# A change to a kernel

A Trainium2 kernel in raw Bass. Each change is traced through the code before it is run; then its result is given, and at the end why.

## The inputs

From the reference program:

~~~python
kernel_name = 'mk_seq_preln_d1_jaxref_r8_d3a063'
~~~

The reference program's inputs, by name, type and shape:

~~~text
L0_attn_hidden_states: float32 [16, 256, 128]
L0_attn_attn_norm_w: float32 [128]
L0_attn_Wq: float32 [128, 64]
L0_attn_Wk: float32 [128, 64]
L0_attn_Wv: float32 [128, 128]
L0_attn_Wg: float32 [128, 128]
L0_attn_Wgk1: float32 [128, 16]
L0_attn_Wgk2: float32 [16, 64]
L0_attn_bgk2: float32 [64]
L0_attn_gnorm_w: float32 [32]
L0_attn_Wo: float32 [128, 128]
L0_attn_mlp_norm_w: float32 [128]
L0_attn_W_gate: float32 [128, 352]
L0_attn_W_up: float32 [128, 352]
L0_attn_W_down: float32 [352, 128]
L0_ffn_ew: float32 [6, 3]
L0_ffn_act_w: float32 [6]
L0_ffn_We: float32 [20, 128, 128]
L0_ffn_be: float32 [20, 128]
L0_ffn_Wq: float32 [6, 128, 128]
L0_ffn_Wk: float32 [6, 128, 128]
L0_ffn_Wv: float32 [6, 128, 128]
L0_ffn_Wo: float32 [6, 128, 128]
L0_ffn_ln_g: float32 [128]
L0_ffn_ln_b: float32 [128]
~~~

## The kernel

This version passes the check below. Parts that the changes do not touch are left out, as marked.

~~~python
from contextlib import ExitStack
import numpy as np
import concourse.bass as bass
from concourse import mybir
ALU = mybir.AluOpType
ACT = mybir.ActivationFunctionType
AX_X = mybir.AxisListType.X
F32 = mybir.dt.float32
F32R = mybir.dt.float32r
U32 = mybir.dt.uint32
P = 128
D = 128
BATCH, T = 16, 256
TILES = BATCH * T // P
LN_EPS, RMS_EPS, FFN_LN_EPS = 1e-5, 1e-6, 1e-6
GH, DK, DV, CHUNK = 4, 16, 32, 64
QK = GH * DK
GATE_NORM = 16.0
RANK = 16
MLP = 352
MT = 3
MROWS = [128, 128, MLP - 256]
TPI = 4
TOK = TPI * P
ITERS = TILES // TPI
BPI = TOK // T
NODES, MAX_PREV, EDGES = 6, 5, 20
H, DH = 8, 16
PAIRS = H // 2
KT = T // P
LIVE = 4
STEPS = NODES * LIVE
GROUPS = BATCH // LIVE
GCOL = 4
VW = 32
PARTS = 3
ROWS = PARTS * 32
UNITS = PAIRS * KT
AT = dict(pv1=2, qk=8, rawT=11, v=14, ctxT=14, proj=17, pv0=23, a_raw=5, a_qk=11, a_v=23, a_ctxT=14, a_node=23, d_ctx=11, f0=23, a_f=5)
S_LEAD, MAX_LEAD, EXP_LEAD = 3, 2, 1
PROBS = 2
PE_SWAP = 0
SBANK = (0, 1, 7)
ACT_UNITS = (1, 3, 6)
STACK_DMAS = PARTS * 3
def graph():
    out, at = [], 0
    for c in range(NODES):
        n = min(c + 1, MAX_PREV)
        s = c - n
        out.append(dict(e=(at + n - 1, at, at + n // 2), src=(c - 1, s, s + n // 2)))
        at += n
    return out
GRAPH = graph()
LOGS = "natural_log_exp_and_others"
GATE_BANK, UP_BANK = (6, 7, 6), (6, 7, 7)
class Event:
    def __init__(self, sem, place, events):
        self.sem, self.place, self.events = sem, place, events
    def at(self, n):
        return n * self.events + self.place
C_ID, C_CUM, C_MASK, C_MEAN, C_HEAD, C_STATE, C_END = 0, 128, 256, 768, 896, 900, 1028
def constants():
    c = np.zeros((P, C_END), np.float32)
    i = np.arange(P)
    c[:, C_ID:C_ID + P] = np.eye(P)
    causal = (i[:, None] <= i[None, :]) & (i[:, None] // CHUNK == i[None, :] // CHUNK)
    c[:, C_CUM:C_CUM + P] = causal
    c[:, C_MASK:C_MASK + GH * P] = np.tile(causal, (1, GH))
    c[:, C_MEAN:C_MEAN + P] = (i[:, None] // DV == i[None, :] // DV) / DV
    r = np.arange(QK)
    c[:QK, C_HEAD:C_HEAD + GH] = r[:, None] // DK == np.arange(GH)[None, :]
    c[:QK, C_STATE:C_STATE + P] = r[:, None] // DK == i[None, :] // DV
    return c
def build(nc, a, consts, out):
    ds = bass.ds
    with ExitStack() as ctx:
        def sb(name, shape, dt=F32):
            return ctx.enter_context(nc.sbuf_tensor(name, shape, dt))
        def sem(name):
            return ctx.enter_context(nc.semaphore(name))
        bank = [ctx.enter_context(nc.psum_tensor(f"bank{n}", [P, 512], F32)) for n in range(8)]
        def quads(n):
            return bank[n][:, :].rearrange("p (t d) -> p t d", t=4)
# ... lines 85 to 92 left out
        xT = sb("xT", [P, TILES * P])
# ... lines 94 to 100 left out
        one_col = sb("one_col", [P, 1])
        cols = sb("cols", [P, 3])
        w_res = sb("w_res", [P, NODES, D])
        w_fold = sb("w_fold", [P, NODES, 3, D])
        w_out = sb("w_out", [P, NODES, D])
        bcol = sb("bcol", [P, NODES, 3])
        nb5 = sb("nb5", [P, D])
        lng = sb("lng", [P, 2, D])
        scal = sb("scal", [P, NODES * 4])
        kz = [sb(f"kz{b}", [ROWS, H, T], F32R) for b in range(LIVE)]
        qs = [sb(f"qs{b}", [ROWS, PAIRS, T], F32R) for b in range(LIVE)]
        hl = [sb(f"hl{n}", [P, 2, 2 * T], F32R) for n in range(2)]
        parts = nc.dram_tensor("parts", (LIVE, P, 2, 2 * T), F32, kind="Internal").ap()
        UW = 16900
        region = sb("region", [P, UW])
        def carver():
            at = [0]
            def carve(*dims, rows=P):
                n = int(np.prod(dims))
                v = region[0:rows, at[0]:at[0] + n]
                at[0] += n
                assert at[0] <= UW, at[0]
                if len(dims) == 2:
                    v = v.rearrange("p (a b) -> p a b", a=dims[0])
                elif len(dims) == 3:
                    v = v.rearrange("p (a b c) -> p a b c", a=dims[0], b=dims[1])
                return v
            return carve, at
        carve, _ = carver()
# ... lines 130 to 171 left out
        carve, at = carver()
        at[0] = 0
# ... lines 174 to 176 left out
        weT = carve(2, 3 * D)
        be_rows = carve(D, rows=EDGES)
        beT = carve(EDGES)
        bprod = carve(NODES, 4)
        wgk1 = carve(RANK)
        wgk1T = carve(P, rows=RANK)
        wgk2 = carve(QK, rows=RANK)
        nb5w = carve(D)
        carve, _ = carver()
        x0T = carve(LIVE, T)
        node = carve(LIVE, NODES - 1, T)
        vaug = [carve(KT, H * VW) for _ in range(LIVE)]
        prob = [carve(2, T) for _ in range(PROBS)]
        probT = carve(H, KT * T)
        raw = carve(2 * T)
        rec = carve(KT * H)
        ctxc = carve(KT, D)
        qk = [carve(2 * T) for _ in range(2)]
        ctxT = [carve(T) for _ in range(2)]
        mx = [carve(UNITS, 2) for _ in range(2)]
        fy = carve(KT, D)
        fst = carve(KT, 6)
        fmv = carve(KT)
        fsm = carve(3, KT)
        fve = carve(KT)
        fr = carve(KT)
        frt = carve(3, KT)
        def names(text):
            return {n: sem(n) for n in text.split()}
        def chain(name, events):
            one, events = sem(name), events.split()
            return {e: Event(one, k + 1, len(events)) for k, e in enumerate(events)}
        L = names("x_in const_in wa_in gk_in wo_in mlp_in cols_in nodew_in scal_in ln_in")
        S = names("wz_ok wa_ok wfirst_ok we_t we_c fold_ps fold_ok be_t be_c "
                  "bias_w w_out_ok am0 eps_ok one_ok zero_ok prep_a prep_d")
        A = names("xn_ok h_ok hT_ps hT_ok z_ps b_ps eb_ok q_ps k_ps qe_ok ke_ok qbd_ok "
# ... lines 213 to 215 left out
        B = names("qk_ps v_ps2 qk_ok hi_ok lo_ok vals_ok s_ps max_ok exp_ok pT_ps pT_act pT_dve pv_ok "
# ... lines 217 to 229 left out
        stored = [sem(f"stored{n}") for n in range(2)]
        stacked = [sem(f"stacked{b}") for b in range(LIVE)]
        x0_in = [sem(f"x0_in{b}") for b in range(LIVE)]
        x_d = a["L0_attn_hidden_states"].rearrange("b t d -> (b t) d").rearrange("(n p) d -> p n d", p=P)
        out_d = out.rearrange("b t d -> (b t) d").rearrange("(n t p) d -> n p t d", t=KT, p=P)
        def col(v):
            return v.rearrange("(d a) -> d a", a=1)
        def slots(eng, body):
            for n in range(-1, 3):
                body(*(m if m >= 0 else None for m in (n + 1, n, n - 1, n - 2)))
            with eng.Fori(3, ITERS - 1) as n:
                body(n + 1, n, n - 1, n - 2)
            for n in range(ITERS - 1, ITERS + 2):
                body(*(m if m < ITERS else None for m in (n + 1, n, n - 1, n - 2)))
        LAST = STEPS * GROUPS
        def node_slots(eng, body, tail=4):
            def run(base, m):
                def step(off):
                    k = m - off
                    if isinstance(base, int):
                        n = base * STEPS + k
                        if n < 0 or n >= LAST:
                            return None
                        return Step(n // STEPS, n % STEPS)
                    return Step(base + k // STEPS, k % STEPS)
                body(step)
            for m in range(tail):
                run(0, m)
            with eng.Fori(0, GROUPS - 1) as i:
                for m in range(tail, tail + STEPS):
                    run(i, m)
            for m in range(tail, tail + STEPS):
                run(GROUPS - 1, m)
        class Step:
            def __init__(self, it, m):
                self.it, self.m, self.c, self.b = it, m, m // LIVE, m % LIVE
                self.n2 = m % 2
            def count(self, per=1, plus=0):
                return self.it * (STEPS * per) + (self.m * per + plus)
            def number(self):
                return self.count()
            def nodes(self):
                return self.it * ((NODES - 1) * LIVE) + min(self.m + 1, (NODES - 1) * LIVE)
            def finals(self):
                return self.it * LIVE + max(0, self.m + 1 - (NODES - 1) * LIVE)
            def back(self, k):
                if self.m >= k:
                    return Step(self.it, self.m - k)
                if isinstance(self.it, int) and self.it == 0:
                    return None
                return Step(self.it - 1, self.m - k + STEPS)
            def stacks(self):
                return self.it * (16 * STACK_DMAS * NODES) + 16 * STACK_DMAS * (self.c + 1)
        def ahead(step, u):
            return step(2 - u // UNITS), u % UNITS
        def score_bank(s, u):
            return bank[SBANK[(s.m * UNITS + u) % len(SBANK)]]
        def copy_unit(eng, x, u):
            pr, qt = u // KT, u % KT
            eng.wait_ge(B["pT_ps"], x.count(UNITS, u + 1))
            last = x.back(1)
            if last is not None and u in (0, 1, UNITS // 2, UNITS // 2 + 1):
                eng.wait_ge(B["pv_ok"], last.count(2, 2 * u // UNITS + 1))
            to = probT[:, 2 * pr:2 * pr + 2, :].rearrange("p h (k q) -> p h k q", k=KT)[:, :, :, qt * P:(qt + 1) * P]
            src = bank[2 + u % 2][:, :].rearrange("p (h k q) -> p h k q", h=2, k=KT)
            if u in ACT_UNITS:
                eng.activation(to, src, ACT.Copy).then_inc(B["pT_act"], 1)
            else:
                eng.tensor_copy(to, src).then_inc(B["pT_dve"], 1)
        def copies(s, upto, eng):
            mine = [u for u in range(UNITS) if (u in ACT_UNITS) == (eng == "act")]
            return s.count(len(mine), sum(u < upto for u in mine))
        def update(bb, c):
            at = (bb * 2 + c // 2) * D
            return bank[[3, 1][c % 2]][0:QK, at:at + D]
        block = ctx.enter_context(nc.Block())
        @block.sync
        def _(sp):
# ... lines 308 to 326 left out
            def phase(step):
                s = step(0)
                if s is None:
                    return
                if isinstance(s.it, int) and s.it == 0 and s.m < LIVE:
                    sp.wait_ge(S["zero_ok"], s.b + 1)
                sp.wait_ge(B["lo_ok"], s.count(1, 1))
                sp.dma_start(parts[s.b], hl[s.n2][:, :, :].bitcast(F32)).then_inc(stored[s.n2], 16)
                sp.wait_ge(stored[s.n2], s.it * (16 * STEPS // 2) + 16 * (s.m // 2 + 1))
                for blk in range(PARTS):
                    kp, qp = blk % 2, blk // 2
                    rows = blk * 32
                    for odd in range(2):
                        src = parts[s.b, :, kp, 0:T].rearrange("(j s r) t -> s r j t", j=PAIRS, s=2)[odd]
                        sp.dma_start(kz[s.b][rows + 16 * odd:rows + 16 * odd + 16, odd::2, :].bitcast(F32), src)\
                            .then_inc(stacked[s.b], 16)
                    src = parts[s.b, :, qp, T:2 * T].rearrange("(j r) t -> r j t", j=PAIRS)
                    sp.dma_start(qs[s.b][rows:rows + 32, :, :].bitcast(F32), src).then_inc(stacked[s.b], 16)
            node_slots(sp, phase)
        @block.gpsimd
        def _(pool):
# ... lines 348 to 353 left out
            pool.memset(eps_col[:, :], RMS_EPS).then_inc(S["eps_ok"], 1)
            pool.memset(one_col[:, :], 1.0).then_inc(S["one_ok"], 1)
            pool.wait_ge(S["prep_a"], 1)
            pool.wait_ge(S["prep_d"], 1)
            pool.memset(am, 0.0).then_inc(S["am0"], 1)
            def first(f, i, k, j):
# ... lines 360 to 363 left out
                if i is not None:
                    if k is not None:
                        pool.wait_ge(A["x2_ok"].sem, A["x2_ok"].at(k))
                    pool.wait_ge(A["h_ok"], i + 1)
                    pool.tensor_tensor(xn, hh, xs.unsqueeze(2).to_broadcast([P, TPI, D]), ALU.mult).then_inc(A["xn_ok"], 1)
                if k is not None:
                    pool.wait_ge(A["rstd2_ok"].sem, A["rstd2_ok"].at(k))
                    pool.tensor_tensor(nn, x2, rr2.unsqueeze(2).to_broadcast([P, TPI, D]), ALU.mult).then_inc(A["n_ok"], 1)
                if k is not None:
                    tiles = xall[:, ds(TPI * k, TPI), :]
                    pool.tensor_tensor(tiles, x2, tiles, ALU.add).then_inc(A["res_ok"], 1)
            slots(pool, first)
            pool.wait_ge(A["xT_ok"], ITERS)
            for b in range(LIVE):
                v = vaug[b].rearrange("p k (h w) -> p k h w", w=VW)
                pool.memset(v[:, :, :, DH + 1:], 0.0)
                pool.memset(v[:, :, :, DH:DH + 1], 1.0).then_inc(B["vones"], 1)
            pool.memset(fy, 0.0).then_inc(B["fy_free"], 1)
            for b in range(LIVE):
                pool.dma_start(x0T[:, b, :], xT[:, T * b:T * b + T]).then_inc(x0_in[b], 16)
            def phase(step):
                z = step(4)
                if z is not None and z.c < NODES - 1:
                    z = None
                if z is not None:
                    f = z.it * LIVE + z.b
                    tiles = xall[:, ds(f * KT, KT), :]
                    pool.wait_ge(B["fbn"].sem, B["fbn"].at(f))
                    pool.tensor_tensor(fsm[:, 0, :], fst[:, :, 1], fst[:, :, 4], ALU.add)
                    pool.tensor_tensor(fsm[:, 1, :], fst[:, :, 1], fst[:, :, 4], ALU.subtract)
                    pool.tensor_tensor(fsm[:, 2, :], fst[:, :, 2], fst[:, :, 5], ALU.add).then_inc(B["fsm"].sem, 1)
                    pool.wait_ge(B["fsm"].sem, B["fsm"].at(f))
                    pool.tensor_tensor(fsm[:, 1, :], fsm[:, 1, :], fsm[:, 1, :], ALU.mult)
                    pool.tensor_scalar(fmv, fsm[:, 0, :], 0.5, None, ALU.mult)
                    pool.tensor_scalar(fsm[:, 2, :], fsm[:, 2, :], 4.0 / D, 4.0 * FFN_LN_EPS, ALU.mult, ALU.add).then_inc(B["fsd"].sem, 1)
                    pool.wait_ge(B["fsd"].sem, B["fsd"].at(f))
                    pool.tensor_tensor(fve, fsm[:, 2, :], fsm[:, 1, :], ALU.add).then_inc(B["fve_ok"].sem, 1)
                    pool.wait_ge(B["fra"].sem, B["fra"].at(f))
                    pool.tensor_tensor(frt[:, 0, :], fr, fr, ALU.mult)
                    pool.tensor_scalar(frt[:, 1, :], fr, 1.5, None, ALU.mult)
                    pool.tensor_scalar(frt[:, 2, :], fve, -0.125, None, ALU.mult).then_inc(B["frb"].sem, 1)
                    pool.wait_ge(B["frb"].sem, B["frb"].at(f))
                    pool.tensor_tensor(frt[:, 0, :], frt[:, 0, :], frt[:, 2, :], ALU.mult).then_inc(B["frc"].sem, 1)
                    pool.wait_ge(B["frc"].sem, B["frc"].at(f))
                    pool.tensor_tensor(frt[:, 0, :], frt[:, 0, :], fr, ALU.mult).then_inc(B["frd"].sem, 1)
                    pool.wait_ge(B["frd"].sem, B["frd"].at(f))
                    pool.tensor_tensor(fr, frt[:, 0, :], frt[:, 1, :], ALU.add).then_inc(B["fr_ok"].sem, 1)
                    pool.wait_ge(B["fr_ok"].sem, B["fr_ok"].at(f))
                    pool.tensor_tensor(fy, fy, fmv.unsqueeze(2).to_broadcast([P, KT, D]), ALU.subtract).then_inc(B["fc_ok"].sem, 1)
                    pool.wait_ge(B["fc_ok"].sem, B["fc_ok"].at(f))
                    pool.tensor_tensor(fy, fy, fr.unsqueeze(2).to_broadcast([P, KT, D]), ALU.mult).then_inc(B["fyn_ok"].sem, 1)
                s = step(0)
                if s is not None:
                    pool.wait_ge(B["qk_ok"], s.count(1, 1))
                    old = s.back(2)
                    if old is not None:
                        pool.wait_ge(stored[s.n2], old.it * (16 * STEPS // 2) + 16 * (old.m // 2 + 1))
                    pool.tensor_tensor(hl[s.n2][:, 0, :], qk[s.n2], one_col[:, :].to_broadcast([P, 2 * T]), ALU.mult)\
                        .then_inc(B["hi_ok"], 1)
                    pool.wait_ge(B["hi_ok"], s.count(1, 1))
                    pool.tensor_tensor(hl[s.n2][:, 1, :], qk[s.n2], hl[s.n2][:, 0, :].bitcast(F32), ALU.subtract)\
                        .then_inc(B["lo_ok"], 1)
                s = step(1)
                if s is not None and s.c == NODES - 1:
                    pool.wait_ge(B["qk_ps"], s.count(1, 1))
                    if not (isinstance(s.it, int) and s.it == GROUPS - 1):
                        pool.dma_start(x0T[:, s.b, :], xT[:, ds((s.it + 1) * (LIVE * T) + s.b * T, T)])\
                            .then_inc(x0_in[s.b], 16)
                if z is not None:
                    pool.wait_ge(B["fyn_ok"].sem, B["fyn_ok"].at(f))
                    pool.tensor_tensor(fy, fy, lng[:, 0:1, :].to_broadcast([P, KT, D]), ALU.mult).then_inc(B["fg_ok"].sem, 1)
                    pool.wait_ge(B["fg_ok"].sem, B["fg_ok"].at(f))
                    pool.tensor_tensor(fy, fy, lng[:, 1:2, :].to_broadcast([P, KT, D]), ALU.add).then_inc(B["fb_ok"].sem, 1)
                    pool.wait_ge(B["fb_ok"].sem, B["fb_ok"].at(f))
                    pool.tensor_tensor(tiles, fy, tiles, ALU.add).then_inc(B["fy_free"], 1)
                    pool.wait_ge(B["fy_free"], f + 2)
                    pool.dma_start(out_d[f], tiles).then_inc(B["out_stored"], 16)
            pool.wait_ge(L["ln_in"], 32)
            pool.wait_ge(S["one_ok"], 1)
            node_slots(pool, phase)
            pool.wait_ge(B["out_stored"], 16 * BATCH)
        @block.scalar
        def _(act):
            act.dma_start(wgk1, a["L0_attn_Wgk1"]).then_inc(L["gk_in"], 16)
            act.dma_start(wgk2, a["L0_attn_Wgk2"]).then_inc(L["gk_in"], 16)
            act.dma_start(bgk[:, :], a["L0_attn_bgk2"].partition_broadcast(P)).then_inc(L["gk_in"], 16)
            act.dma_start(we_raw, a["L0_ffn_We"].rearrange("e d n -> d e n")).then_inc(L["nodew_in"], 16)
            for j, w in enumerate(("Wq", "Wk", "Wv")):
# ... lines 452 to 465 left out
            def first(f, i, k, j):
# ... lines 467 to 472 left out
                    act.activation(keT, bank[2][:, 0:TPI * QK].rearrange("p (t k) -> p t k", t=TPI), ACT.Copy).then_inc(A["keT_ok"], 1)
                if k is not None:
                    act.wait_ge(A["x2_ok"].sem, A["x2_ok"].at(k))
                    for t in range(TPI):
                        n = act.activation(nn[:, t, :], x2[:, t, :], ACT.Square, accum_out=ss[:, t:t + 1])
                    n.then_inc(A["ss_ok"].sem, 1)
                    inverse_root(ve2, rr2, k, "ve2_ok", "r2l", "r2a")
                if f is not None:
                    inverse_root(ve, rr, f, "ve_ok", "rl", "ra")
                if j is not None:
                    gate_tanh(j, 0)
                    gate_tanh(j, 1)
                if i is not None:
                    act.wait_ge(A["g_ps"], i + 1)
                    act.activation(sg, bank[0][:, :], ACT.Tanh, scale=0.5).then_inc(A["eg_ok"], 1)
                if j is not None:
                    gate_tanh(j, 2)
                if k is not None:
                    act.wait_ge(A["nT_ps"], k + 1)
# ... lines 492 to 498 left out
                if f is not None:
                    act.wait_ge(A["za_ok"].sem, A["za_ok"].at(f))
                    act.activation(za, za, ACT.Exp).then_inc(A["e_ok"].sem, 1)
                    act.wait_ge(A["e_ok"].sem, A["e_ok"].at(f))
                    act.activation(za, za, ACT.Ln, bias=1.0).then_inc(A["l_ok"].sem, 1)
                if i is not None:
                    act.wait_ge(A["o_ps"].sem, A["o_ps"].at(i))
# ... lines 506 to 510 left out
                if i is not None:
                    act.wait_ge(S["eps_ok"], 1)
                    act.wait_ge(A["ms_ps"].sem, A["ms_ps"].at(i))
                    act.activation(sq, bank[5][:, :], ACT.Ln, bias=eps_col[:, 0:1]).then_inc(A["msl_ok"].sem, 1)
                    act.wait_ge(A["msl_ok"].sem, A["msl_ok"].at(i))
                    act.activation(sq, sq, ACT.Exp, scale=-0.5).then_inc(A["rstd_ok"].sem, 1)
# ... lines 517 to 521 left out
                    act.activation(vsb, quads(4), ACT.Copy).then_inc(A["v_ok"], 1)
                if j is not None:
                    act.wait_ge(A["xT_ps"], j + 1)
                    act.activation(xT[:, ds(j * TOK, TOK)], bank[7][:, :], ACT.Copy).then_inc(A["xT_ok"], 1)
            def inverse_root(v, r, n, ready, log, done, sems=A, scale=1.0):
                act.wait_ge(sems[ready].sem, sems[ready].at(n))
                act.activation(r, v, ACT.Ln, scale=scale).then_inc(sems[log].sem, 1)
                act.wait_ge(sems[log].sem, sems[log].at(n))
                act.activation(r, r, ACT.Exp, scale=-0.5).then_inc(sems[done].sem, 1)
            def gate_tanh(j, m):
                act.wait_ge(A["gate_ps"], j * MT + m + 1)
                if m == 2:
                    act.wait_ge(A["hid_ok"], j * MT + m - 1)
                act.activation(eg[0:MROWS[m], m % 2, :], bank[GATE_BANK[m]][0:MROWS[m], :], ACT.Tanh, scale=0.5).then_inc(A["eg2_ok"], 1)
            slots(act, first)
            act.preload_act_table_set(LOGS)
            def phase(step):
                s, x, d, z = step(0), step(2), step(3), step(4)
                def others(at):
                    if at == AT["a_raw"] and d is not None:
                        act.wait_ge(B["pv_ok"], d.count(2, 2))
                        last = d.back(1)
                        if last is not None:
                            act.wait_ge(B["rawT_ps"].sem, B["rawT_ps"].at(last.number()))
                        act.activation(raw, bank[4 + d.n2][:, :], ACT.Copy).then_inc(B["raw_ok"].sem, 1)
                    if at == AT["a_qk"] and s is not None:
                        act.wait_ge(B["qk_ps"], s.count(1, 1))
                        old = s.back(2)
                        if old is not None:
                            act.wait_ge(B["lo_ok"], old.count(1, 1))
                        act.activation(qk[s.n2][:, 0:T], bank[6][:, 0:T], ACT.Identity, bias=bcol[:, s.c, 1:2])
                        act.activation(qk[s.n2][:, T:2 * T], bank[6][:, T:2 * T], ACT.Identity, bias=bcol[:, s.c, 0:1])\
                            .then_inc(B["qk_ok"], 1)
                    if at == AT["a_v"] and s is not None:
                        act.wait_ge(B["v_ps2"], s.count(1, 1))
                        if isinstance(s.it, int) and s.it == 0 and s.m < LIVE:
                            act.wait_ge(B["vones"], s.b + 1)
                        v = vaug[s.b].rearrange("p k (h w) -> p k h w", w=VW)
                        act.activation(v[:, :, :, 0:DH], bank[6][:, 0:T].rearrange("p (k h d) -> p k h d", k=KT, h=H),
                                       ACT.Copy).then_inc(B["vals_ok"], 1)
                    if at == AT["a_ctxT"] and d is not None:
                        act.wait_ge(B["ctxT_ps"].sem, B["ctxT_ps"].at(d.number()))
                        act.activation(ctxT[d.n2], bank[4 + d.n2][:, 0:T], ACT.Copy).then_inc(B["ctxT_ok"].sem, 1)
                    if at == AT["a_node"] and d is not None and d.c < NODES - 1:
                        act.wait_ge(B["node_ps"].sem, B["node_ps"].at(d.number()))
                        act.activation(node[:, d.b, d.c, :], bank[4 + d.n2][:, T:2 * T], ACT.Identity, bias=bcol[:, d.c, 2:3])\
                            .then_inc(B["node_ok"], 1)
                    if at == AT["a_f"] and z is not None and z.c == NODES - 1:
                        inverse_root(fve, fr, z.it * LIVE + z.b, "fve_ok", "frl", "fra", B, 0.25)
                for u in range(UNITS):
                    others(3 * u)
                    exps(*ahead(step, u + EXP_LEAD))
                    others(3 * u + 1)
                    if x is not None and u in ACT_UNITS:
                        copy_unit(act, x, u)
                    others(3 * u + 2)
            def exps(s, u):
                if s is None:
                    return
                act.wait_ge(B["max_ok"], s.count(UNITS, u + 1))
                back = s.count(UNITS, u - PROBS + 1)
                if not (isinstance(back, int) and back < 1):
                    act.wait_ge(B["pT_ps"], back)
                for k in range(2):
                    i = act.activation(prob[u % PROBS][:, k, :], score_bank(s, u)[:, k * T:(k + 1) * T], ACT.Exp, bias=mx[s.n2][:, u, k:k + 1])
                i.then_inc(B["exp_ok"], 1)
            node_slots(act, phase)
        @block.vector
        def _(dve):
            def scale_q(c):
                return scal[:, 3 * c:3 * c + 1]
# ... lines 593 to 632 left out
            dve.wait_ge(S["bias_w"], 1)
            dve.tensor_tensor(bcol[:, :, 2:3], bcol[:, :, 2:3], bprod[:, :, 3:4], ALU.add).then_inc(S["bias_f"].sem, 1)
            dve.wait_ge(S["bias_f"].sem, S["bias_f"].at(0))
            dve.tensor_copy(nb5w, bcol[:, NODES - 1, 2:3].to_broadcast([P, D])).then_inc(S["nb_b"].sem, 1)
            dve.wait_ge(S["nb_ps"].sem, S["nb_ps"].at(0))
            dve.tensor_copy(nb5[:, :], bank[6][:, 256:256 + D]).then_inc(S["prep_d"], 1)
            dve.wait_ge(S["prep_a"], 1)
            def first(f, i, k, j):
# ... lines 641 to 721 left out
                if f is not None:
                    dve.wait_ge(A["z_ps"], f + 1)
                    zps = bank[1][:, 0:TPI * QK].rearrange("p (t k) -> p t k", t=TPI)
                    dve.tensor_tensor(zb, zps, bgk[:, :].unsqueeze(1).to_broadcast([P, TPI, QK]), ALU.add).then_inc(A["zb_ok"].sem, 1)
                    dve.wait_ge(A["zb_ok"].sem, A["zb_ok"].at(f))
                    dve.scalar_tensor_tensor(za, zb, -1.0, zb, ALU.mult, ALU.min).then_inc(A["za_ok"].sem, 1)
# ... lines 728 to 731 left out
                if f is not None:
                    dve.wait_ge(A["l_ok"].sem, A["l_ok"].at(f))
                    dve.scalar_tensor_tensor(gl, zb, 0.0, za, ALU.min, ALU.subtract).then_inc(A["gl_ok"].sem, 1)
                if j is not None:
                    newton(dve, ve3, rr3, rt3, j, "r3a", "r3b", "r3c", "rstd3_ok")
# ... lines 737 to 741 left out
            def moments(stats, mv, t, n, got, first, second, done, A=A):
                dve.wait_ge(A[got].sem, A[got].at(n))
                dve.tensor_tensor(t[:, 0, :], stats[:, :, 1], stats[:, :, 4], ALU.add)
                dve.tensor_tensor(t[:, 1, :], stats[:, :, 1], stats[:, :, 4], ALU.subtract)
                dve.tensor_tensor(t[:, 2, :], stats[:, :, 2], stats[:, :, 5], ALU.add).then_inc(A[first].sem, 1)
                dve.wait_ge(A[first].sem, A[first].at(n))
                dve.tensor_scalar(mv[:, 0, :], t[:, 0, :], 0.5, None, ALU.mult)
                dve.scalar_tensor_tensor(t[:, 1, :], t[:, 1, :], 0.25, t[:, 1, :], ALU.mult, ALU.mult).then_inc(A[second].sem, 1)
                dve.wait_ge(A[second].sem, A[second].at(n))
                dve.scalar_tensor_tensor(mv[:, 1, :], t[:, 2, :], 1.0 / D, t[:, 1, :], ALU.mult, ALU.add).then_inc(A[done].sem, 1)
            def newton(eng, v, r, t, n, first, second, third, done, A=A):
                eng.wait_ge(A[first].sem, A[first].at(n))
                eng.tensor_tensor(t, r, r, ALU.mult).then_inc(A[second].sem, 1)
                eng.wait_ge(A[second].sem, A[second].at(n))
                eng.scalar_tensor_tensor(t, t, -0.5, v, ALU.mult, ALU.mult).then_inc(A[third].sem, 1)
                eng.wait_ge(A[third].sem, A[third].at(n))
                eng.scalar_tensor_tensor(r, t, 1.5, r, ALU.add, ALU.mult).then_inc(A[done].sem, 1)
            def ends(bb, c):
                at = bb * T + (c + 1) * CHUNK - 1
                return ebq[:, at:at + 1]
            def silu_gate(j, m):
                n = MROWS[m]
                dve.wait_ge(A["eg2_ok"], j * MT + m + 1)
                dve.scalar_tensor_tensor(eg[0:n, m % 2, :], eg[0:n, m % 2, :], 1.0, bank[GATE_BANK[m]][0:n, :], ALU.add, ALU.mult)\
                    .then_inc(A["si_ok"], 1)
            def times_up(j, m):
                n = MROWS[m]
                dve.wait_ge(A["up_ps"], j * MT + m + 1)
                dve.wait_ge(A["si_ok"], j * MT + m + 1)
                dve.tensor_tensor(hid[0:n, m, :], bank[UP_BANK[m]][0:n, :], eg[0:n, m % 2, :], ALU.mult).then_inc(A["hid_ok"], 1)
            def scores(i, t):
                dve.wait_ge(S["am0"], 1)
                dve.wait_ge(a_ps[t], i + 1)
                dve.copy_predicated(am[:, t, :], causal, bank[[4, 2][t % 2]][:, :]).then_inc(A["am_ok"], 1)
            slots(dve, first)
            def phase(step):
                s, x, d = step(0), step(2), step(3)
                def others(at):
                    if at == AT["d_ctx"] and d is not None:
                        dve.wait_ge(B["rawT_ps"].sem, B["rawT_ps"].at(d.number()))
                        t = bank[4 + d.n2][:, :].rearrange("p (a w) -> p a w", w=VW)
                        dve.reciprocal(rec, t[:, :, DH]).then_inc(B["rec_ok"].sem, 1)
                        last = d.back(1)
                        if last is not None:
                            dve.wait_ge(B["ctxT_ps"].sem, B["ctxT_ps"].at(last.number()))
                        dve.wait_ge(B["rec_ok"].sem, B["rec_ok"].at(d.number()))
                        dve.tensor_tensor(ctxc.rearrange("p t (h d) -> p (t h) d", h=H), t[:, :, 0:DH],
                                          rec.unsqueeze(2).to_broadcast([P, KT * H, DH]), ALU.mult).then_inc(B["ctxc_ok"].sem, 1)
                    if d is not None and d.c == NODES - 1:
                        f = d.it * LIVE + d.b
                        if at == AT["f0"]:
                            dve.wait_ge(B["node_ps"].sem, B["node_ps"].at(d.number()))
                            dve.wait_ge(B["fy_free"], f + 1)
                            dve.tensor_tensor(fy, bank[4 + d.n2][:, T:2 * T].rearrange("p (t d) -> p t d", t=KT),
                                              nb5[:, :].unsqueeze(1).to_broadcast([P, KT, D]), ALU.add).then_inc(B["fin_read"].sem, 1)
                            dve.wait_ge(B["fin_read"].sem, B["fin_read"].at(f))
                            for t in range(KT):
                                k = dve.bn_stats(fst[:, t, :], fy[:, t, :])
                            k.then_inc(B["fbn"].sem, 1)
                for u in range(UNITS):
                    others(3 * u)
                    maxes(*ahead(step, u + MAX_LEAD))
                    others(3 * u + 1)
                    if x is not None and u not in ACT_UNITS:
                        copy_unit(dve, x, u)
                    others(3 * u + 2)
            def maxes(s, u):
                if s is None:
                    return
                dve.wait_ge(B["s_ps"], s.count(UNITS, u + 1))
                dve.tensor_reduce(mx[s.n2][:, u, :], score_bank(s, u)[:, :].rearrange("p (h k) -> p h k", h=2), AX_X, ALU.max,
                                  negate=True).then_inc(B["max_ok"], 1)
            node_slots(dve, phase)
        @block.tensor
        def _(pe):
            def mm(o, w, x, start=True, stop=True, skip=False):
                return pe.matmul(o, w, x, start=start, stop=stop, skip_group_check=skip)
            pe.wait_ge(L["const_in"], 16)
            pe.wait_ge(L["gk_in"], 48)
            pe.transpose(bank[6][0:RANK, 0:P], wgk1, ident).then_inc(S["gk1_t"].sem, 1)
            pe.wait_ge(S["gk1_c"].sem, S["gk1_c"].at(0))
            mm(bank[6][:, 128:128 + QK], wgk1T, wgk2).then_inc(S["gk_ps"].sem, 1)
            pe.wait_ge(L["nodew_in"], 16 * 6)
            pe.transpose(bank[7][:, 0:EDGES], be_rows, ident[0:EDGES, 0:EDGES]).then_inc(S["be_t"], 1)
# ... lines 826 to 852 left out
            pe.wait_ge(S["wa_ok"], 1)
            mm(bank[6][:, 256:256 + D], nb5w, ident).then_inc(S["nb_ps"].sem, 1)
            pe.wait_ge(S["prep_d"], 1)
            def first(f, i, k, j):
                if j is not None:
                    pe.wait_ge(A["nT_ok"], j + 1)
                    gate(j, 0)
                if k is not None:
                    pe.wait_ge(A["u_ok"].sem, A["u_ok"].at(k))
                    for t in range(TPI):
                        n = mm(bank[5][:, t * P:(t + 1) * P], uu[:, t * P:(t + 1) * P], wo[:, :])
                    n.then_inc(A["at_ps"].sem, 1)
                if i is not None:
                    pe.wait_ge(A["ke_ok"], i + 1)
                    mm(bank[0][:, :], wa[:, 2 * QK + D:], hT).then_inc(A["g_ps"], 1)
                    for t in range(TPI):
                        n = pe.transpose(bank[2][:, t * QK:(t + 1) * QK], ke[:, t * P:(t + 1) * P], ident[0:QK, 0:QK])
                    n.then_inc(A["keT_ps"], 1)
                if j is not None:
                    if not (isinstance(j, int) and j == 0):
                        pe.wait_ge(A["xT_ok"], j)
                    gate(j, 1)
                if i is not None:
# ... lines 876 to 943 left out
                if f is not None:
                    mm(bank[2][0:QK, :], wa[:, 0:QK], hT).then_inc(A["q_ps"], 1)
                    mm(bank[3][0:QK, :], wa[:, QK:2 * QK], hT).then_inc(A["k_ps"], 1)
                if i is not None:
                    pe.wait_ge(A["sq_ok"].sem, A["sq_ok"].at(i))
                    mm(bank[5][:, :], mean_dv, sq).then_inc(A["ms_ps"].sem, 1)
                if f is not None:
                    pe.wait_ge(A["gl_ok"].sem, A["gl_ok"].at(f))
                    for t in range(TPI):
                        n = mm(bank[1][0:QK, t * P:(t + 1) * P], gl[:, t, :], cum)
                    n.then_inc(A["b_ps"], 1)
                    for t in range(TPI):
                        n = mm(bank[4][:, t * P:(t + 1) * P], hT[:, t * P:(t + 1) * P], wa[:, 2 * QK:2 * QK + D])
                    n.then_inc(A["v_ps"], 1)
                if j is not None:
                    pe.wait_ge(A["xn2_ok"], j + 1)
                    for t in range(TPI):
                        n = pe.transpose(bank[7][:, t * P:(t + 1) * P], x1n[:, t, :], ident)
                    n.then_inc(A["xT_ps"], 1)
            def heads_scores(i, t):
                mm(bank[[4, 2][t % 2]][:, :].rearrange("p (h c) -> p h c", h=GH), ke[:, t * P:(t + 1) * P],
                   qbd[:, :, t * P:(t + 1) * P]).then_inc(a_ps[t], 1)
            def gate(j, m):
                mm(bank[GATE_BANK[m]][0:MROWS[m], :], wgu[:, 0, m * P:m * P + MROWS[m]], nT).then_inc(A["gate_ps"], 1)
            def up(j, m):
                mm(bank[UP_BANK[m]][0:MROWS[m], :], wgu[:, 1, m * P:m * P + MROWS[m]], nT).then_inc(A["up_ps"], 1)
            slots(pe, first)
            pe.wait_ge(A["xT_ok"], ITERS)
            def source(s, n):
                return x0T[:, s.b, :] if n < 0 else node[:, s.b, n, :]
            def pv(s, g):
                upto = UNITS // 2 * (g + 1)
                pe.wait_ge(B["pT_dve"], copies(s, upto, "dve"))
                pe.wait_ge(B["pT_act"], copies(s, upto, "act"))
                if g == 0:
                    pe.wait_ge(B["vals_ok"], s.count(1, 1))
                    old = s.back(2)
                    if old is not None:
                        if old.c < NODES - 1:
                            pe.wait_ge(B["node_ok"], old.nodes())
                        else:
                            pe.wait_ge(B["fin_read"].sem, B["fin_read"].at(old.finals() - 1))
                for kt in range(KT):
                    for j in range(GCOL):
                        h = g * GCOL + j
                        k = mm(bank[4 + s.n2][32 * j:32 * j + 32, g * T:(g + 1) * T], vaug[s.b][:, kt, VW * h:VW * h + VW],
                               probT[:, h, kt * T:(kt + 1) * T], start=(kt == 0), stop=(kt == KT - 1), skip=True)
                k.then_inc(B["pv_ok"], 1)
            def phase(step):
                s, x, d = step(0), step(2), step(3)
                def others(at):
                    if at == AT["pv1"] and d is not None:
                        pv(d, 1)
                    if at == AT["qk"] and s is not None:
                        g = GRAPH[s.c]["src"]
                        pe.wait_ge(x0_in[s.b], 16 * s.it + 16)
                        if s.c > 0:
                            pe.wait_ge(B["node_ok"], s.back(LIVE).nodes())
                        last = s.back(1)
                        if last is not None:
                            pe.wait_ge(B["vals_ok"], last.count(1, 1))
                        mm(bank[6][:, 0:T], w_fold[:, s.c, 1, :], source(s, g[1]))
                        mm(bank[6][:, T:2 * T], w_fold[:, s.c, 0, :], source(s, g[0])).then_inc(B["qk_ps"], 1)
                    if at == AT["rawT"] and d is not None:
                        pe.wait_ge(B["raw_ok"].sem, B["raw_ok"].at(d.number()))
                        for qt in range(KT):
                            for g in range(2):
                                a = (qt * 2 + g) * P
                                k = pe.transpose(bank[4 + d.n2][:, a:a + P], raw[:, g * T + qt * P:g * T + (qt + 1) * P], ident)
                        k.then_inc(B["rawT_ps"].sem, 1)
                    if at == AT["v"] and s is not None:
                        pe.wait_ge(B["qk_ok"], s.count(1, 1))
                        for kt in range(KT):
                            k = mm(bank[6][:, kt * P:(kt + 1) * P], source(s, GRAPH[s.c]["src"][2])[:, kt * P:(kt + 1) * P], w_fold[:, s.c, 2, :])
                        k.then_inc(B["v_ps2"], 1)
                    if at == AT["ctxT"] and d is not None:
                        pe.wait_ge(B["ctxc_ok"].sem, B["ctxc_ok"].at(d.number()))
                        for qt in range(KT):
                            k = pe.transpose(bank[4 + d.n2][:, qt * P:(qt + 1) * P], ctxc[:, qt, :], ident)
                        k.then_inc(B["ctxT_ps"].sem, 1)
                    if at == AT["proj"] and d is not None:
                        project(d)
                    if at == AT["pv0"] and x is not None:
                        pv(x, 0)
                for u in range(UNITS):
                    others(3 * u)
                    if PE_SWAP:
                        scores(*ahead(step, u + S_LEAD))
                    else:
                        transposes(x, u)
                    others(3 * u + 1)
                    if PE_SWAP:
                        transposes(x, u)
                    else:
                        scores(*ahead(step, u + S_LEAD))
                    others(3 * u + 2)
            def transposes(x, u):
                if x is None:
                    return
                pe.wait_ge(B["exp_ok"], x.count(UNITS, u + 1))
                if u >= 2 or x.back(1) is not None:
                    w, v = (x, u - 2) if u >= 2 else (x.back(1), u + UNITS - 2)
# ... lines 1046 to 1052 left out
            def scores(s, u):
                if s is None:
                    return
                pr, qt = u // KT, u % KT
                if u == 0:
                    pe.wait_ge(stacked[s.b], s.stacks())
                back = s.count(UNITS, u - len(SBANK) + 1)
                if not (isinstance(back, int) and back < 1):
                    pe.wait_ge(B["exp_ok"], back)
                mm(score_bank(s, u)[:, :].rearrange("p (h k) -> p h k", h=2), qs[s.b][:, pr, qt * P:(qt + 1) * P],
                   kz[s.b][:, 2 * pr:2 * pr + 2, :]).then_inc(B["s_ps"], 1)
            def project(d):
                to, prev, ctx_n = bank[4 + d.n2], source(d, GRAPH[d.c]["src"][0]), ctxT[d.n2]
                pe.wait_ge(B["ctxT_ok"].sem, B["ctxT_ok"].at(d.number()))
                if d.c < NODES - 1:
                    mm(to[:, T:2 * T], w_res[:, d.c, :], prev, stop=False)
                    mm(to[:, T:2 * T], w_out[:, d.c, :], ctx_n, start=False).then_inc(B["node_ps"].sem, 1)
                else:
                    for t in range(KT):
                        r, o = slice(t * P, (t + 1) * P), slice(T + t * P, T + (t + 1) * P)
                        mm(to[:, o], prev[:, r], w_res[:, d.c, :], stop=False)
                        k = mm(to[:, o], ctx_n[:, r], w_out[:, d.c, :], start=False)
                    k.then_inc(B["node_ps"].sem, 1)
            node_slots(pe, phase)
_INS = ['L0_attn_hidden_states', 'L0_attn_attn_norm_w', 'L0_attn_Wq', 'L0_attn_Wk', 'L0_attn_Wv', 'L0_attn_Wg', 'L0_attn_Wgk1',
# ... lines 1078 to 1080 left out
def kernel(**inputs):
# ... lines 1082 to 1085 left out
    for name in _INS:
        v = np.ascontiguousarray(inputs[name])
        arrays[f"in_{name}"] = v
        aps[name] = nc.dram_tensor(f"in_{name}", v.shape, mybir.dt.from_np(v.dtype), kind="ExternalInput").ap()
    arrays["in_constants"] = constants()
    consts = nc.dram_tensor("in_constants", (P, C_END), F32, kind="ExternalInput").ap()
    out = nc.dram_tensor("out_0", (BATCH, T, D), F32, kind="ExternalOutput").ap()
# ... lines 1093 to 1096 left out
~~~

## The check

Each version is built for the chip and then run in the instruction-level simulator with its race detector on. The run must end, and the outputs must be finite and agree with the reference within bounds. A version can fail by a data race, a semaphore race, a deadlock, NaN or inf, wrong values, a read of memory that it has not written, or a refusal by the build. The simulator fills memory that was never written with NaN and refuses most reads of bytes that still belong to an earlier tile.

## Change 1, to the kernel above

~~~diff
--- before.py
+++ after.py
@@ -38,6 +38,7 @@
 UNITS = PAIRS * KT
 AT = dict(pv1=2, qk=8, rawT=11, v=14, ctxT=14, proj=17, pv0=23, a_raw=5, a_qk=11, a_v=23, a_ctxT=14, a_node=23, d_ctx=11, f0=23, a_f=5)
 S_LEAD, MAX_LEAD, EXP_LEAD = 3, 2, 1
+EARLY = 2
 PROBS = 2
 PE_SWAP = 0
 SBANK = (0, 1, 7)
@@ -110,8 +111,10 @@
         kz = [sb(f"kz{b}", [ROWS, H, T], F32R) for b in range(LIVE)]
         qs = [sb(f"qs{b}", [ROWS, PAIRS, T], F32R) for b in range(LIVE)]
         hl = [sb(f"hl{n}", [P, 2, 2 * T], F32R) for n in range(2)]
+        x0T = sb("x0T", [P, LIVE, T])
+        qk = [sb(f"qk{n}", [P, 2 * T])[:, :] for n in range(2)]
         parts = nc.dram_tensor("parts", (LIVE, P, 2, 2 * T), F32, kind="Internal").ap()
-        UW = 16900
+        UW = 16908
         region = sb("region", [P, UW])
         def carver():
             at = [0]
@@ -183,7 +186,6 @@
         wgk2 = carve(QK, rows=RANK)
         nb5w = carve(D)
         carve, _ = carver()
-        x0T = carve(LIVE, T)
         node = carve(LIVE, NODES - 1, T)
         vaug = [carve(KT, H * VW) for _ in range(LIVE)]
         prob = [carve(2, T) for _ in range(PROBS)]
@@ -191,7 +193,6 @@
         raw = carve(2 * T)
         rec = carve(KT * H)
         ctxc = carve(KT, D)
-        qk = [carve(2 * T) for _ in range(2)]
         ctxT = [carve(T) for _ in range(2)]
         mx = [carve(UNITS, 2) for _ in range(2)]
         fy = carve(KT, D)
@@ -268,6 +269,8 @@
                 return self.it * (STEPS * per) + (self.m * per + plus)
             def number(self):
                 return self.count()
+            def early(self):
+                return isinstance(self.it, int) and self.it == 0 and self.m < EARLY
             def nodes(self):
                 return self.it * ((NODES - 1) * LIVE) + min(self.m + 1, (NODES - 1) * LIVE)
             def finals(self):
@@ -280,6 +283,10 @@
                 return Step(self.it - 1, self.m - k + STEPS)
             def stacks(self):
                 return self.it * (16 * STACK_DMAS * NODES) + 16 * STACK_DMAS * (self.c + 1)
+        def early_steps(f, i, k, j):
+            if i is None and k is not None and isinstance(k, int) and k == ITERS - 1:
+                return [Step(0, m) for m in range(EARLY)]
+            return []
         def ahead(step, u):
             return step(2 - u // UNITS), u % UNITS
         def score_bank(s, u):
@@ -372,6 +379,23 @@
                 if k is not None:
                     tiles = xall[:, ds(TPI * k, TPI), :]
                     pool.tensor_tensor(tiles, x2, tiles, ALU.add).then_inc(A["res_ok"], 1)
+                if f is None and i is not None:
+                    pool.wait_ge(A["xT_ok"], -(-LIVE // BPI))
+                    for b in range(LIVE):
+                        pool.dma_start(x0T[:, b, :], xT[:, T * b:T * b + T]).then_inc(x0_in[b], 16)
+                for s in early_steps(f, i, k, j):
+                    split(s)
+            def split(s):
+                pool.wait_ge(B["qk_ok"], s.count(1, 1))
+                old = s.back(2)
+                if old is not None:
+                    pool.wait_ge(stored[s.n2], old.it * (16 * STEPS // 2) + 16 * (old.m // 2 + 1))
+                pool.tensor_tensor(hl[s.n2][:, 0, :], qk[s.n2], one_col[:, :].to_broadcast([P, 2 * T]), ALU.mult)\
+                    .then_inc(B["hi_ok"], 1)
+                pool.wait_ge(B["hi_ok"], s.count(1, 1))
+                pool.tensor_tensor(hl[s.n2][:, 1, :], qk[s.n2], hl[s.n2][:, 0, :].bitcast(F32), ALU.subtract)\
+                    .then_inc(B["lo_ok"], 1)
+            pool.wait_ge(S["one_ok"], 1)
             slots(pool, first)
             pool.wait_ge(A["xT_ok"], ITERS)
             for b in range(LIVE):
@@ -379,8 +403,6 @@
                 pool.memset(v[:, :, :, DH + 1:], 0.0)
                 pool.memset(v[:, :, :, DH:DH + 1], 1.0).then_inc(B["vones"], 1)
             pool.memset(fy, 0.0).then_inc(B["fy_free"], 1)
-            for b in range(LIVE):
-                pool.dma_start(x0T[:, b, :], xT[:, T * b:T * b + T]).then_inc(x0_in[b], 16)
             def phase(step):
                 z = step(4)
                 if z is not None and z.c < NODES - 1:
@@ -413,16 +435,8 @@
                     pool.wait_ge(B["fc_ok"].sem, B["fc_ok"].at(f))
                     pool.tensor_tensor(fy, fy, fr.unsqueeze(2).to_broadcast([P, KT, D]), ALU.mult).then_inc(B["fyn_ok"].sem, 1)
                 s = step(0)
-                if s is not None:
-                    pool.wait_ge(B["qk_ok"], s.count(1, 1))
-                    old = s.back(2)
-                    if old is not None:
-                        pool.wait_ge(stored[s.n2], old.it * (16 * STEPS // 2) + 16 * (old.m // 2 + 1))
-                    pool.tensor_tensor(hl[s.n2][:, 0, :], qk[s.n2], one_col[:, :].to_broadcast([P, 2 * T]), ALU.mult)\
-                        .then_inc(B["hi_ok"], 1)
-                    pool.wait_ge(B["hi_ok"], s.count(1, 1))
-                    pool.tensor_tensor(hl[s.n2][:, 1, :], qk[s.n2], hl[s.n2][:, 0, :].bitcast(F32), ALU.subtract)\
-                        .then_inc(B["lo_ok"], 1)
+                if s is not None and not s.early():
+                    split(s)
                 s = step(1)
                 if s is not None and s.c == NODES - 1:
                     pool.wait_ge(B["qk_ps"], s.count(1, 1))
@@ -439,7 +453,6 @@
                     pool.wait_ge(B["fy_free"], f + 2)
                     pool.dma_start(out_d[f], tiles).then_inc(B["out_stored"], 16)
             pool.wait_ge(L["ln_in"], 32)
-            pool.wait_ge(S["one_ok"], 1)
             node_slots(pool, phase)
             pool.wait_ge(B["out_stored"], 16 * BATCH)
         @block.scalar
@@ -479,6 +492,8 @@
                     inverse_root(ve2, rr2, k, "ve2_ok", "r2l", "r2a")
                 if f is not None:
                     inverse_root(ve, rr, f, "ve_ok", "rl", "ra")
+                for s in early_steps(f, i, k, j):
+                    copy_qk(s, bank[2 + s.m])
                 if j is not None:
                     gate_tanh(j, 0)
                     gate_tanh(j, 1)
@@ -528,6 +543,13 @@
                 act.activation(r, v, ACT.Ln, scale=scale).then_inc(sems[log].sem, 1)
                 act.wait_ge(sems[log].sem, sems[log].at(n))
                 act.activation(r, r, ACT.Exp, scale=-0.5).then_inc(sems[done].sem, 1)
+            def copy_qk(s, src):
+                act.wait_ge(B["qk_ps"], s.count(1, 1))
+                old = s.back(2)
+                if old is not None:
+                    act.wait_ge(B["lo_ok"], old.count(1, 1))
+                act.activation(qk[s.n2][:, 0:T], src[:, 0:T], ACT.Identity, bias=bcol[:, s.c, 1:2])
+                act.activation(qk[s.n2][:, T:2 * T], src[:, T:2 * T], ACT.Identity, bias=bcol[:, s.c, 0:1]).then_inc(B["qk_ok"], 1)
             def gate_tanh(j, m):
                 act.wait_ge(A["gate_ps"], j * MT + m + 1)
                 if m == 2:
@@ -544,14 +566,8 @@
                         if last is not None:
                             act.wait_ge(B["rawT_ps"].sem, B["rawT_ps"].at(last.number()))
                         act.activation(raw, bank[4 + d.n2][:, :], ACT.Copy).then_inc(B["raw_ok"].sem, 1)
-                    if at == AT["a_qk"] and s is not None:
-                        act.wait_ge(B["qk_ps"], s.count(1, 1))
-                        old = s.back(2)
-                        if old is not None:
-                            act.wait_ge(B["lo_ok"], old.count(1, 1))
-                        act.activation(qk[s.n2][:, 0:T], bank[6][:, 0:T], ACT.Identity, bias=bcol[:, s.c, 1:2])
-                        act.activation(qk[s.n2][:, T:2 * T], bank[6][:, T:2 * T], ACT.Identity, bias=bcol[:, s.c, 0:1])\
-                            .then_inc(B["qk_ok"], 1)
+                    if at == AT["a_qk"] and s is not None and not s.early():
+                        copy_qk(s, bank[6])
                     if at == AT["a_v"] and s is not None:
                         act.wait_ge(B["v_ps2"], s.count(1, 1))
                         if isinstance(s.it, int) and s.it == 0 and s.m < LIVE:
@@ -862,6 +878,8 @@
                     for t in range(TPI):
                         n = mm(bank[5][:, t * P:(t + 1) * P], uu[:, t * P:(t + 1) * P], wo[:, :])
                     n.then_inc(A["at_ps"].sem, 1)
+                for s in early_steps(f, i, k, j):
+                    project_qk(s, bank[2 + s.m])
                 if i is not None:
                     pe.wait_ge(A["ke_ok"], i + 1)
                     mm(bank[0][:, :], wa[:, 2 * QK + D:], hT).then_inc(A["g_ps"], 1)
@@ -960,6 +978,15 @@
                     for t in range(TPI):
                         n = pe.transpose(bank[7][:, t * P:(t + 1) * P], x1n[:, t, :], ident)
                     n.then_inc(A["xT_ps"], 1)
+            def source(s, n):
+                return x0T[:, s.b, :] if n < 0 else node[:, s.b, n, :]
+            def project_qk(s, to):
+                g = GRAPH[s.c]["src"]
+                pe.wait_ge(x0_in[s.b], 16 * s.it + 16)
+                if s.c > 0:
+                    pe.wait_ge(B["node_ok"], s.back(LIVE).nodes())
+                mm(to[:, 0:T], w_fold[:, s.c, 1, :], source(s, g[1]))
+                mm(to[:, T:2 * T], w_fold[:, s.c, 0, :], source(s, g[0])).then_inc(B["qk_ps"], 1)
             def heads_scores(i, t):
                 mm(bank[[4, 2][t % 2]][:, :].rearrange("p (h c) -> p h c", h=GH), ke[:, t * P:(t + 1) * P],
                    qbd[:, :, t * P:(t + 1) * P]).then_inc(a_ps[t], 1)
@@ -969,8 +996,6 @@
                 mm(bank[UP_BANK[m]][0:MROWS[m], :], wgu[:, 1, m * P:m * P + MROWS[m]], nT).then_inc(A["up_ps"], 1)
             slots(pe, first)
             pe.wait_ge(A["xT_ok"], ITERS)
-            def source(s, n):
-                return x0T[:, s.b, :] if n < 0 else node[:, s.b, n, :]
             def pv(s, g):
                 upto = UNITS // 2 * (g + 1)
                 pe.wait_ge(B["pT_dve"], copies(s, upto, "dve"))
@@ -994,16 +1019,11 @@
                 def others(at):
                     if at == AT["pv1"] and d is not None:
                         pv(d, 1)
-                    if at == AT["qk"] and s is not None:
-                        g = GRAPH[s.c]["src"]
-                        pe.wait_ge(x0_in[s.b], 16 * s.it + 16)
-                        if s.c > 0:
-                            pe.wait_ge(B["node_ok"], s.back(LIVE).nodes())
+                    if at == AT["qk"] and s is not None and not s.early():
                         last = s.back(1)
                         if last is not None:
                             pe.wait_ge(B["vals_ok"], last.count(1, 1))
-                        mm(bank[6][:, 0:T], w_fold[:, s.c, 1, :], source(s, g[1]))
-                        mm(bank[6][:, T:2 * T], w_fold[:, s.c, 0, :], source(s, g[0])).then_inc(B["qk_ps"], 1)
+                        project_qk(s, bank[6])
                     if at == AT["rawT"] and d is not None:
                         pe.wait_ge(B["raw_ok"].sem, B["raw_ok"].at(d.number()))
                         for qt in range(KT):
~~~

### Trace

1. Hunks in order.
- `EARLY = 2` is a new constant.
- `x0T` and `qk` leave the `region` carve and become own SBUF tensors; `UW` goes from 16900 to 16908. `node`, `vaug` and the later carves slide down.
- `Step.early()` is true for group 0, m = 0 and 1. `early_steps` returns those two steps in one trip of `slots`.
- Pool: the `x0T` loads move into `first`. `split(s)` holds the hi/lo writes of `hl` and runs early for two steps. The wait on `one_ok` moves up.
- Act: `copy_qk(s, src)` is factored out, with source `bank[2 + s.m]` when early and `bank[6]` otherwise.
- PE: `project_qk(s, to)` is factored out and called early into banks 2 and 3. `source` moves up. In `phase` the `AT["qk"]` branch, with its `vals_ok` wait, is guarded by `not s.early()`.

2. Which trip is early? TILES = 32, so ITERS = 8. The tail of `slots` has n = 7 (f None, i 7, k 6, j 5), n = 8 (f and i None, k 7, j 6) and n = 9 (only j 7). `i is None and k == ITERS - 1` holds at n = 8 only. In the `Fori` part i is not None, and in the head n = -1 has k None. So each engine calls its early code once, for m = 0 and 1.

3. Is `x0T` loaded in time? `f is None and i is not None` holds at n = 7 only. BPI = 512/256 = 2, so `-(-LIVE // BPI)` is 2, and `xT_ok` >= 2 covers columns 0..1023, the four loads' range. Pool issues them at the end of n = 7. PE's `pe.wait_ge(x0_in[s.b], 16 * s.it + 16)` asks for 16 at n = 8. The later reload, still in `phase`, brings 32 for group 1. The counts agree.

4. Space and aliasing. The growth is 4096 + 4096 + 32 = 8224 bytes per partition. The full total cannot be formed, since several `sb` lines are left out. The second carve sums to 15950 words before and 13902 after, under `UW`. Could a shifted carve overwrite live first-phase data? Pool's memsets of `vaug` and `fy` follow `pool.wait_ge(A["xT_ok"], ITERS)`. PE enters its second phase behind the same wait, and Act's `prob` and DVE's `mx` follow PE's `s_ps`. The early writes to SBUF go to `x0T`, `qk`, `hl`, `kz` and `qs`, all outside `region`. No fault is visible.

5. Does the early trip deadlock? PE at n = 8 runs `gate(6,0)`, the `at_ps` matmuls, then `project_qk` for 0 and 1, which waits on `x0_in` only because c = 0. Act runs `inverse_root(ve2...)`, whose input follows `at_ps`, then `copy_qk` with `qk_ps` >= 1 and 2. `back(2)` is None for both steps. Pool then runs `split` with `qk_ok` >= 1 and 2. No engine waits forward. `one_ok` is Pool's own memset, waited for before `slots`. SP sees `lo_ok` earlier, but keeps its `zero_ok` wait before writing `kz`.

6. Operands and names of the early code. Matmul output goes to PSUM banks 2 and 3, halves 0:256 and 256:512, each within one bank. Act reads PSUM and writes SBUF; Pool touches only SBUF, so its lack of a PSUM port does not matter. `bcol` and `w_fold` are made in preparation; PE waits for `prep_d` before `first`.

7. Are banks 2 and 3 free at n = 8? In the printed code bank 2 holds q, `keT` and odd scores, bank 3 k and updates, all i or f work, absent at n = 8. The last such work is for i = 7, and PE has waited for `u_ok` at 7. The middle of `first` is left out on every engine, so a k or j user of these banks cannot be excluded. The next printed user is the `prob` transposes, behind `exp_ok`, whose exps come later in Act's queue than `copy_qk`. The printed lines show no conflict.

8. Now the removed wait. Formerly every step with a predecessor ran `pe.wait_ge(B["vals_ok"], last.count(1, 1))` before writing q and k into bank 6. That wait also protected the previous step's v in bank 6 until Act had copied it. Steps 0 and 1 now skip the whole branch. Their q and k use banks 2 and 3, but v still does `mm(bank[6][:, kt * P:(kt + 1) * P], ...)`, behind `pe.wait_ge(B["qk_ok"], s.count(1, 1))` only. Is v of step 1 still ordered after Act's read of v of step 0?

9. PE by hand in `node_slots`.
- m = 0: s = step 0, x and d None. `AT["qk"]` is skipped. At 14, `qk_ok` >= 1 is met since the early trip; two matmuls write columns 0:256 of bank 6 and `v_ps2` becomes 1. `transposes(None, u)` returns. `scores` gets step(2) or step(1), both None.
- m = 1: s = step 1, x = step(2) = None, d None. `AT["qk"]` is skipped. For u = 0..4 `ahead` gives step(2), which is None. At 14 (u = 4), `qk_ok` >= 2 is likewise met since the early trip, and two matmuls write columns 0:256 of bank 6 again. The first `scores` with its `stacked` wait comes at u = 5, after this.

So PE meets no wait tied to Act's second-phase work between the two v writes.

10. Act by hand. At m = 0, `a_v` = 23: `act.wait_ge(B["v_ps2"], 1)`, then `vones` >= 1 from Pool's memsets, then a read of `bank[6][:, 0:T]` and `vals_ok` = 1. Can anything put this read before PE's second write? `qk_ok` = 2 comes from `copy_qk` at n = 8, earlier in Act's queue, so it says nothing about the copy. `vals_ok` is next waited for by PE at step 2 (value 2), after v of step 1. Nothing orders the pair.

11. The two accesses touch the same bytes. The Trainium skill's PSUM page says TensorE writing and ScalarE reading one bank and quadrant must be kept apart, since the hardware does not arbitrate. Besides the collision, step 0 could take step 1's v.

12. Later steps: step 2 is not early and waits for `vals_ok` >= 2 before bank 6. From there the old protocol holds. In later groups `early()` is false. The hole is exactly v(0) read against v(1) write.

13. Weighing. Loads, counts, aliasing and the early trip close as far as the printed lines go. The missing `vals_ok` order on bank 6 is present on every schedule, and a race detector meets it at the first two steps of the second phase, before any output comparison. The forecast is a data race in PSUM bank 6 between PE's v matmul of step 1 and Act's copy of step 0's v.

Verdict before the run: it fails with a data race (chance of passing: 4 in 100).

### Result

The version failed with a data race.

~~~text
PsumBankConflict: PSUM bank conflict (core 0): Activation READ(bank6) and the earlier PE WRITE(bank6) both use PSUM bank 6, partitions 0-31, and nothing orders them: the earlier instruction is PE instruction #760 and engine Activation is only synchronized with PE instructions through #758.
Prior Instruction I-9382 :  PE Matmult out=[dt.float32@bank6_set+128:[[512, 128], [1, 128]]] in=[dt.float32@w_fold_set+256:[[2304, 128], [1, 128]], dt.float32@x0T_set+384:[[1024, 128], [1, 128]]] start_tensor_calc=True stop_tensor_calc=True tile_size=(128, 128) tile_position=(0, 0)  update:S[v_ps2]++1
Current Instruction I-2037 : ACT Activation wait:S[vones]>=1 out=[dt.float32@region_set+5120:[[16908, 128], [32, 16], [1, 16]]] in=[dt.float32@bank6_set:[[512, 128], [1, 256]], 0, 1, 0] func=ActivationFunctionType.Copy  update:S[vals_ok]++1
~~~

## Trying a fix

Steps 8 to 11 found this. PE #760 is step 1's second v matmul (`bank6_set+128`, `x0T_set+384`); the Activation copies step 0's v into `vaug[0]` (`region_set+5120`), synchronized only through #758. Step 1's v must wait for `vals_ok` >= 1; waiting there leaves early q and k free.

~~~diff
--- before.py
+++ after.py
@@ -1033,4 +1033,7 @@
                         k.then_inc(B["rawT_ps"].sem, 1)
                     if at == AT["v"] and s is not None:
+                        last = s.back(1)
+                        if s.early() and last is not None:
+                            pe.wait_ge(B["vals_ok"], last.count(1, 1))
                         pe.wait_ge(B["qk_ok"], s.count(1, 1))
                         for kt in range(KT):
~~~

Step 1's v now follows Act's completed copy of step 0's v, and step 2 already waits for `vals_ok` >= 2. The new wait needs only `v_ps2` >= 1 and `vones` >= 1, both independent of step 1's v, so no cycle arises. The second `vals_ok` increment follows the wait. Remaining risk lies in shifted `region` tiles and left-out users of memory, which the early stop may have hidden; it weighs less than the plain cure. Chance of passing: 90 in 100.

The patched version passed the check.

The patched version passed, which confirms that the reported fault is cured and that no second fault showed in the simulator; it was not run on a chip. The patch adds one wait, for step 1 alone, since step 0 has no predecessor. It keeps the early trip for q and k. What it gives up is letting step 1's v matmuls run before Act has copied step 0's v.

## Why change 1 failed

The deciding rule is that two engines using the same 32-partition quadrant of one PSUM bank need an order between them; it comes from the Trainium skill's PSUM page and from the message. Before the change, the `vals_ok` wait in the `AT["qk"]` branch protected these lines: PE reached the next v matmuls only after Act had copied the previous v.

By that page a chip can be harmed too: overlap raises `PSUM_COLLISION`, and by the code a late copy puts step 1's v into `vaug[0]` (chip, not run).

The trace in hindsight. Steps 8 to 10 decided it, and they hold. Two places are loose in wording: the sums in step 4 belong to the third printed `carver()`, that of the second phase, and in step 7 Pool's left-out lines stand at the start of its `first`, while no `first` is printed for SP. Steps 5 to 7 rest partly on left-out lines: the maker of `ve2` and any unseen user of banks 2 and 3 in `first`, and the makers of `w_fold` and `bcol` in the preparation before it. Step 7 said so; steps 5 and 6 did not. The lines of `transposes` that write banks 2 and 3 are left out as well; that step 7's next user has these banks is seen only from the reads in `copy_unit`. The patched version keeps the early trip, banks 2 and 3 and the moved buffers, so in the simulator those doubts are settled.

To carry over. When a step's first use of a PSUM bank is moved to another bank and its branch skipped, list the waits inside that branch and check whether any later access to the old bank relied on one of them.
